# A change to a kernel

A Trainium2 kernel in Tile for eight cores. Each change is traced through the code before it is run; then its result is given, and at the end why.

## The inputs

From the reference program:

~~~python
kernel_name = 'mk_xattn_ffn_d1_seqx_r8_eff607'
~~~

The reference program's inputs, by name, type and shape, before any split over the cores:

~~~text
x: bfloat16 [64, 64, 128]
ctx_1024: bfloat16 [64, 64, 128]
L0_xattn_Wq: bfloat16 [128, 1024]
L0_xattn_Wk: bfloat16 [128, 1024]
L0_xattn_Wv: bfloat16 [128, 1024]
L0_xattn_Wo: bfloat16 [1024, 128]
L0_ffn_scale: bfloat16 [128]
L0_ffn_centroids: bfloat16 [8, 128]
L0_ffn_up_w: bfloat16 [8, 128, 512]
L0_ffn_down_w: bfloat16 [8, 256, 128]
~~~

## The kernel

This version passes the check below.

~~~python
from contextlib import ExitStack
import concourse.bass as bass
from concourse import mybir
F32 = mybir.dt.float32
BF16 = mybir.dt.bfloat16
F16 = mybir.dt.float16
U32 = mybir.dt.uint32
ALU = mybir.AluOpType
ACT = mybir.ActivationFunctionType
AX = mybir.AxisListType
class Plan:
    SLOTS = 8
    def __init__(self):
        self.ops = {}
    def op(self, key, cost, deps, fn, alloc=(), free=(), t=0, at=0.0):
        assert key not in self.ops, key
        for d in deps:
            assert d in self.ops, (key, d)
        self.ops[key] = dict(key=key, cost=cost, deps=list(deps), fn=fn, alloc=tuple(alloc), free=tuple(free), t=t, at=at, n=len(self.ops))
    def order(self, bias):
        ops = self.ops
        level = {k: 0.0 for k in ops}
        users = {k: [] for k in ops}
        for k in reversed(list(ops)):
            o = ops[k]
            level[k] += min(o["cost"].values())
            for d in o["deps"]:
                users[d].append(k)
                level[d] = max(level[d], level[k] + 0.2)
        prio = {k: level[k] + bias * (3 - ops[k]["t"]) for k in ops}
        readers = {}
        for k, o in ops.items():
            for s in o["free"]:
                readers[s] = readers.get(s, 0) + 1
        engine = {}
        done, where, start = {}, {}, {}
        slots = [0.0] * self.SLOTS
        last_free = {}
        waiting = {k: len(o["deps"]) for k, o in ops.items()}
        ready = [k for k in ops if not waiting[k]]
        while ready:
            cands = []
            for k in ready:
                o = ops[k]
                need = len(o["alloc"])
                if need > len(slots):
                    continue
                slot = sorted(slots)[need - 1] if need else 0.0
                best = None
                for e, c in o["cost"].items():
                    b = max([engine.get(e, 0.0), slot, o["at"]] + [done[d] + (0.0 if where[d] == e else 0.2) for d in o["deps"]])
                    if best is None or b + c < best[0]:
                        best = (b + c, b, e)
                cands.append((best[1], best[2], best[0], k))
            assert cands, "no slot"
            first = min(cands)
            near = [c for c in cands if c[1] == first[1] and c[0] <= first[0] + 0.08]
            b, e, f, k = max(near, key=lambda c: (prio[c[3]], -ops[c[3]]["n"]))
            o = ops[k]
            ready.remove(k)
            start[k], done[k], where[k], engine[e] = b, f, e, f
            if o["alloc"]:
                slots = sorted(slots)[len(o["alloc"]):]
            for s in o["free"]:
                readers[s] -= 1
                last_free[s] = max(last_free.get(s, 0.0), f + 0.2)
                if not readers[s]:
                    slots.append(last_free[s])
            for u in users[k]:
                waiting[u] -= 1
                if not waiting[u]:
                    ready.append(u)
        assert len(done) == len(ops)
        self.done, self.start, self.where = done, start, where
        return sorted(ops, key=lambda k: (start[k], ops[k]["n"]))
    def emit(self, nc, bias):
        eng = {"A": nc.scalar, "D": nc.vector, "P": nc.gpsimd, "T": nc.tensor, "S": nc.sync, "-": None}
        for k in self.order(bias):
            self.ops[k]["fn"](eng[self.where[k]])
def input_shard_spec():
    b = (("core_a", "core_b", "hbm"), None, None)
    return {"x": b, "ctx_1024": b}
BIAS = 3.0
def kernel(tc, ins, outs):
    nc = tc.nc
    x, ctx = ins["x"], ins["ctx_1024"]
    out = outs[0]
    with ExitStack() as es:
        cst = es.enter_context(tc.sbuf_pool(name="cst", bufs=1))
        wk = es.enter_context(tc.sbuf_pool(name="wk", bufs=4))
        psum = es.enter_context(tc.psum_pool(name="psum", bufs=8))
        def bank(shape, dt=F32, name="pb"):
            return psum.tile(shape, dt, tag="b", name=name)
        xs = cst.tile([128, 4, 128], BF16, name="xs")
        cs = cst.tile([128, 4, 128], BF16, name="cs")
        wq = cst.tile([128, 1024], BF16, name="wq")
        wkk = cst.tile([128, 1024], BF16, name="wkk")
        wv = cst.tile([128, 1024], BF16, name="wv")
        wo = cst.tile([128, 8, 128], BF16, name="wo")
        upw = cst.tile([128, 8, 512], BF16, name="upw")
        dnw = cst.tile([128, 2, 8, 128], BF16, name="dnw")
        cen = cst.tile([8, 128], BF16, name="cen")
        scl = cst.tile([128, 1], BF16, name="scl")
        nc.sync.dma_start(out=xs[:], in_=x[:, :, :].flatten_outer_dims().rearrange("(t p) d -> p t d", p=128))
        nc.scalar.dma_start(out=cs[:], in_=ctx[:, :, :].flatten_outer_dims().rearrange("(t p) d -> p t d", p=128))
        nc.sync.dma_start(out=wkk[:], in_=ins["L0_xattn_Wk"][:, :])
        nc.sync.dma_start(out=wq[:], in_=ins["L0_xattn_Wq"][:, :])
        nc.sync.dma_start(out=wv[:], in_=ins["L0_xattn_Wv"][:, :])
        nc.sync.dma_start(out=cen[:], in_=ins["L0_ffn_centroids"][:, :])
        nc.sync.dma_start(out=scl[:], in_=ins["L0_ffn_scale"][:].rearrange("(p o) -> p o", o=1))
        nc.sync.dma_start(out=wo[:], in_=ins["L0_xattn_Wo"][:, :].rearrange("(c p) d -> p c d", p=128))
        nc.sync.dma_start(out=upw[:], in_=ins["L0_ffn_up_w"][:, :, :].rearrange("e d h -> d e h"))
        for e in range(8):
            nc.sync.dma_start(out=dnw[:, :, e, :], in_=ins["L0_ffn_down_w"][e, :, :].rearrange("(c p) d -> p c d", p=128))
        identf = cst.tile([128, 128], F32, name="identf")
        ident = cst.tile([128, 128], BF16, name="ident")
        identh = cst.tile([128, 128], F16, name="identh")
        sel = cst.tile([16, 8, 2, 64], BF16, name="sel")
        iota8 = cst.tile([128, 8], U32, name="iota8")
        onef = cst.tile([128, 128], F32, name="onef")
        warm = cst.tile([128, 512], BF16, name="warm")
        neghalf = cst.tile([128, 4], F32, name="neghalf")
        ones2 = cst.tile([128, 2], F16, name="ones2")
        wv4 = wv[:].rearrange("p (j h d) -> p h j d", j=8, h=2)
        cT = cst.tile([128, 4, 128], BF16, name="cT")
        xT = cst.tile([128, 4, 128], F16, name="xT")
        xn = cst.tile([128, 4, 128], F16, name="xn")
        st = cst.tile([128, 4, 6], F32, name="st")
        mv = cst.tile([128, 4, 2], F32, name="mv")
        ve = cst.tile([128, 4], F32, name="ve")
        rstd = cst.tile([128, 4], F32, name="rstd")
        cc = cst.tile([128, 3, 8], F32, name="cc")
        scf = cst.tile([128, 1], F32, name="scf")
        cb = cst.tile([128, 2, 8], F32, name="cb")
        mine = [cst.tile([128, 128], BF16, name=f"mine{t}") for t in range(4)]
        every = [cst.tile([128, 8, 128], BF16, name=f"every{t}") for t in range(4)]
        ov = out[:, :, :].flatten_outer_dims().rearrange("(r t p) d -> t p r d", t=4, p=128)
        es.enter_context(tc.manual_schedule(engines={
            mybir.EngineType.PE, mybir.EngineType.Activation, mybir.EngineType.DVE, mybir.EngineType.Pool}))
        coll = es.enter_context(tc.collective(replica_groups=[list(range(8))], shared_outs=[e[:] for e in every], sems=4))
        P = Plan()
        ps = {}
        def copy(e, out_, in_):
            if e is nc.scalar:
                nc.scalar.copy(out_, in_)
            else:
                e.tensor_copy(out_, in_)
        def setup():
            P.op("dxs", {"-": 0}, [], lambda e: None, at=2.9)
            P.op("dcs", {"-": 0}, [], lambda e: None, at=3.5)
            P.op("dwk", {"-": 0}, [], lambda e: None, at=4.4)
            P.op("dwq", {"-": 0}, [], lambda e: None, at=5.2)
            P.op("dwv", {"-": 0}, [], lambda e: None, at=6.0)
            P.op("dcen", {"-": 0}, [], lambda e: None, at=6.1)
            P.op("dwo", {"-": 0}, [], lambda e: None, at=7.6)
            P.op("dup", {"-": 0}, [], lambda e: None, at=10.8)
            P.op("ddn", {"-": 0}, [], lambda e: None, at=13.7)
            def memsets(e):
                e.memset(onef[:], 1.0)
                e.memset(warm[:], 0.0)
                e.memset(neghalf[:], -0.5)
                e.memset(ones2[:], 0.0)
                e.memset(ones2[0:64, 0:1], 1.0)
                e.memset(ones2[64:128, 1:2], 1.0)
            P.op("ms", {"D": 0.6}, [], memsets)
            P.op("io", {"P": 1.1}, [], lambda e: e.iota(iota8[:], pattern=[[1, 8]], base=0, channel_multiplier=0))
            P.op("idf", {"P": 0.25}, ["ms"], lambda e: e.affine_select(
                out=identf[:], in_=onef[:], pattern=[[-1, 128]], compare_op=ALU.is_equal, fill=0.0, base=0, channel_multiplier=1))
            P.op("sel", {"P": 1.1}, ["idf"], lambda e: e.affine_select(
                out=sel[:], in_=onef[0:16, 0:1].unsqueeze(2).unsqueeze(3).to_broadcast([16, 8, 2, 64]),
                pattern=[[-1, 8], [-8, 2], [0, 64]], compare_op=ALU.is_equal, fill=0.0, base=0, channel_multiplier=1))
            def idents(e):
                e.tensor_copy(ident[:], identf[:])
                e.tensor_copy(identh[:], identf[:])
            P.op("ids", {"D": 0.28}, ["idf"], idents)
            def warmup(e):
                pw = bank([128, 512], F32, "pw")
                for i in range(6):
                    e.matmul(pw[:], lhsT=warm[:, 0:128], rhs=warm[:], start=True, stop=True)
            P.op("warm", {"T": 2.6}, ["ms"], warmup)
            def cT_mm(e):
                pc = ps["pc"] = bank([128, 4, 128], BF16, "pc")
                for t in range(4):
                    e.transpose(pc[:, t, :], cs[:, t, :], ident[:])
            P.op("pc", {"T": 0.4}, ["dcs", "ids"], cT_mm, alloc=["pc"])
            P.op("cT", {"A": 0.48}, ["pc"], lambda e: copy(e, cT[:], ps["pc"][:]), free=["pc"])
            def stats(e):
                for t in range(4):
                    e.bn_stats(out=st[:, t, :], in_=xs[:, t, :])
                for t in range(4):
                    e.bn_aggr(out=mv[:, t, :], in_=st[:, t, :])
                e.tensor_scalar(out=ve[:], in0=mv[:, :, 1], scalar1=1e-5, scalar2=None, op0=ALU.add)
            P.op("st", {"D": 1.15}, ["dxs"], stats)
            P.op("rstd", {"P": 0.75}, ["st", "ms"], lambda e: e.tensor_tensor(out=rstd[:], in0=ve[:], in1=neghalf[:], op=ALU.pow))
            def norm(e):
                for t in range(4):
                    e.tensor_scalar(out=xn[:, t, :], in0=xs[:, t, :], scalar1=mv[:, t, 0:1], scalar2=rstd[:, t : t + 1], op0=ALU.subtract, op1=ALU.mult)
            P.op("xn", {"D": 0.6}, ["rstd"], norm)
            def xT_mm(e):
                px = ps["px"] = bank([128, 4, 128], F16, "px")
                for t in range(4):
                    e.transpose(px[:, t, :], xn[:, t, :], identh[:])
            P.op("px", {"T": 0.3}, ["xn", "ids"], xT_mm, alloc=["px"])
            P.op("xT", {"D": 0.33, "A": 0.48}, ["px"], lambda e: copy(e, xT[:], ps["px"][:]), free=["px"])
            def pcen_mm(e):
                pcen = ps["pcen"] = bank([128, 8], BF16, "pcen")
                e.transpose(pcen[:], cen[:], ident[0:8, 0:8])
            P.op("pcen", {"T": 0.1}, ["dcen", "ids"], pcen_mm, alloc=["pcen"], t=0)
            def cc_v(e):
                e.tensor_copy(scf[:], scl[:])
                e.tensor_copy(cc[:, 2, :], ps["pcen"][:])
                e.tensor_tensor(out=cc[:, 1, :], in0=cc[:, 2, :], in1=cc[:, 2, :], op=ALU.mult)
                e.tensor_scalar(out=cc[:, 0, :], in0=cc[:, 2, :], scalar1=scf[:, 0:1], scalar2=2.0, op0=ALU.mult, op1=ALU.mult)
            P.op("cc", {"D": 0.35}, ["pcen"], cc_v, free=["pcen"], t=0)
            def pcs_mm(e):
                pcs = ps["pcs"] = bank([128, 2, 8], F32, "pcs")
                e.matmul(pcs[:], lhsT=onef[:], rhs=cc[:, 0:2, :], start=True, stop=True)
            P.op("pcs", {"T": 0.15}, ["cc"], pcs_mm, alloc=["pcs"], t=0)
            P.op("cb", {"D": 0.08}, ["pcs"], lambda e: e.tensor_copy(cb[:], ps["pcs"][:]), free=["pcs"], t=0)
        def prog(t):
            T = {}
            def tile(name, shape, dt):
                T[name] = wk.tile(shape, dt, name=name)
            for name, shape, dt in (
                ("KT", [128, 8, 128], F16), ("QT", [128, 8, 128], F16), ("V", [128, 2, 512], F16), ("nm", [128, 16], BF16),
                ("nmT", [16, 128], BF16), ("PT", [128, 8, 128], F16), ("r", [128, 8, 2], F32), ("on", [128, 8, 2, 64], F16),
                ("ot", [128, 8, 128], F16), ("x2", [128, 128], F32), ("s6", [128, 6], F32), ("m2", [128, 2], F32),
                ("v2", [128, 2], F32), ("rs", [128, 2], F32), ("x2T", [128, 128], F32), ("nmean", [128, 1], F32),
                ("s1", [128, 8], F32), ("sc", [128, 8], F32), ("mx8", [128, 8], F32), ("ix8", [128, 8], U32),
                ("maskh", [128, 8], F16), ("xf", [128, 128], F16), ("MI", [128, 8, 128], F16), ("z", [128, 128], F32),
                ("base", [128, 128], F32), ("mxT", [128, 8, 128], F16), ("th", [128, 2, 128], F32), ("u", [128, 2, 128], F32),
                ("h", [128, 2, 128], F16), ("ya", [128, 8, 128], F16),
            ):
                tile(name, shape, dt)
            KT, QT, V, nm, nmT, PT, r, on, ot, x2 = (T[n] for n in "KT QT V nm nmT PT r on ot x2".split())
            s6, m2, v2, rs, x2T, nmean, s1, sc, mx8, ix8 = (T[n] for n in "s6 m2 v2 rs x2T nmean s1 sc mx8 ix8".split())
            maskh, xf, MI, z, base, mxT, th, u, h, ya = (T[n] for n in "maskh xf MI z base mxT th u h ya".split())
            def op(key, cost, deps, fn, alloc=(), free=()):
                dd = [d[1:] if d[0] == "!" else f"{d}.{t}" for d in deps]
                P.op(f"{key}.{t}", cost, dd, fn, [f"{a}.{t}" for a in alloc], [f"{a}.{t}" for a in free], t=t)
            def mk(name, shape, dt=F32):
                b = ps[f"{name}.{t}"] = bank(shape, dt, name)
                return b
            def get(name):
                return ps[f"{name}.{t}"]
            def proj(dst, nm_, w, src, dep):
                for jh in range(2):
                    def mm(e, jh=jh):
                        p = mk(f"{nm_}{jh}", [128, 4, 128])
                        for j in range(4):
                            c = (jh * 4 + j) * 128
                            e.matmul(p[:, j, :], lhsT=w[:, c : c + 128], rhs=src[:, t, :], start=True, stop=True)
                    op(f"{nm_}{jh}", {"T": 0.28}, dep, mm, alloc=[f"{nm_}{jh}"])
                    op(f"e{nm_}{jh}", {"A": 0.48, "D": 0.6}, [f"{nm_}{jh}"],
                       lambda e, jh=jh: copy(e, dst[:, jh * 4 : jh * 4 + 4, :], get(f"{nm_}{jh}")[:]), free=[f"{nm_}{jh}"])
            proj(KT, "pk", wkk, cT, ["!cT", "!dwk"])
            proj(QT, "pq", wq, xT, ["!xT", "!dwq"])
            for b2 in range(2):
                def pv_mm(e, b2=b2):
                    p = mk(f"pv{b2}", [128, 512])
                    for hh in range(2):
                        e.matmul(p[hh * 64 : hh * 64 + 64, :], lhsT=cT[:, t, b2 * 64 : b2 * 64 + 64], rhs=wv4[:, hh, :, :], start=True, stop=True)
                op(f"pv{b2}", {"T": 0.3}, ["!cT", "!dwv"], pv_mm, alloc=[f"pv{b2}"])
                op(f"epv{b2}", {"A": 0.48, "D": 0.6}, [f"pv{b2}"], lambda e, b2=b2: copy(e, V[:, b2, :], get(f"pv{b2}")[:]), free=[f"pv{b2}"])
            def s_mm(e):
                p = [mk("s0", [128, 8, 64]), mk("s1", [128, 8, 64])]
                for j in range(8):
                    for b2 in range(2):
                        for hh in range(2):
                            e.matmul(
                                p[hh][b2 * 64 : b2 * 64 + 64, j, :],
                                lhsT=QT[hh * 64 : hh * 64 + 64, j, b2 * 64 : b2 * 64 + 64],
                                rhs=KT[hh * 64 : hh * 64 + 64, j, b2 * 64 : b2 * 64 + 64],
                                start=True, stop=True,
                            )
            op("s", {"T": 0.4}, ["epk0", "epk1", "epq0", "epq1"], s_mm, alloc=["s0", "s1"])
            for hh in range(2):
                op(f"nm{hh}", {"D": 0.6}, ["s"], lambda e, hh=hh: e.tensor_reduce(
                    out=nm[:, hh * 8 : hh * 8 + 8], in_=get(f"s{hh}")[:], axis=AX.X, op=ALU.max, negate=True), free=[f"s{hh}"])
            op("pn", {"T": 0.08}, ["nm0", "nm1"], lambda e: e.transpose(mk("pn", [16, 128], BF16)[:], nm[:], ident[:]), alloc=["pn"])
            op("nmT", {"D": 0.13, "A": 0.16}, ["pn"], lambda e: copy(e, nmT[:], get("pn")[:]), free=["pn"])
            def st_mm(e):
                p = [mk("st0", [128, 4, 128]), mk("st1", [128, 4, 128])]
                for ji in range(4):
                    for jb in range(2):
                        e.matmul(p[jb][:, ji, :], lhsT=sel[:, jb * 4 + ji, :, :].rearrange("p a b -> p (a b)"), rhs=nmT[:], start=(ji == 0), stop=False, skip_group_check=True)
                for ji in range(4):
                    for b2 in range(2):
                        for hx in range(2):
                            for jb in range(2):
                                hh = hx ^ jb
                                e.matmul(
                                    p[jb][hh * 64 : hh * 64 + 64, ji, b2 * 64 : b2 * 64 + 64],
                                    lhsT=KT[hh * 64 : hh * 64 + 64, jb * 4 + ji, b2 * 64 : b2 * 64 + 64],
                                    rhs=QT[hh * 64 : hh * 64 + 64, jb * 4 + ji, b2 * 64 : b2 * 64 + 64],
                                    start=False, stop=True, skip_group_check=True,
                                )
            op("st", {"T": 1.3}, ["nmT", "!sel"], st_mm, alloc=["st0", "st1"])
            for jb in range(2):
                op(f"PT{jb}", {"A": 0.48}, ["st"], lambda e, jb=jb: e.activation(
                    out=PT[:, jb * 4 : jb * 4 + 4, :], in_=get(f"st{jb}")[:], func=ACT.Exp, scale=0.125), free=[f"st{jb}"])
            def pd_mm(e):
                p = mk("pd", [128, 8, 2])
                for j in range(8):
                    e.matmul(p[:, j, :], lhsT=PT[:, j, :], rhs=ones2[:], start=True, stop=True)
            op("pd", {"T": 0.3}, ["PT0", "PT1"], pd_mm, alloc=["pd"])
            op("r", {"D": 0.17}, ["pd"], lambda e: e.reciprocal(r[:], get("pd")[:]), free=["pd"])
            def o_mm(e):
                p = [mk("o0", [128, 8, 64]), mk("o1", [128, 8, 64])]
                for j in range(8):
                    for b2 in range(2):
                        for hh in range(2):
                            e.matmul(
                                p[hh][b2 * 64 : b2 * 64 + 64, j, :],
                                lhsT=PT[hh * 64 : hh * 64 + 64, j, b2 * 64 : b2 * 64 + 64],
                                rhs=V[hh * 64 : hh * 64 + 64, b2, j * 64 : j * 64 + 64],
                                start=True, stop=True,
                            )
            op("o", {"T": 0.4}, ["PT0", "PT1", "epv0", "epv1", "pd"], o_mm, alloc=["o0", "o1"])
            for hh in range(2):
                op(f"on{hh}", {"D": 0.6}, ["o", "r"], lambda e, hh=hh: e.tensor_tensor(
                    out=on[:, :, hh, :], in0=get(f"o{hh}")[:], in1=r[:, :, hh].unsqueeze(2).to_broadcast([128, 8, 64]), op=ALU.mult), free=[f"o{hh}"])
            for jh in range(2):
                def pot_mm(e, jh=jh):
                    p = mk(f"pot{jh}", [128, 4, 128], F16)
                    for j in range(4):
                        e.transpose(p[:, j, :], on[:, jh * 4 + j, :, :].rearrange("p h d -> p (h d)"), identh[:])
                op(f"pot{jh}", {"T": 0.28}, ["on0", "on1"], pot_mm, alloc=[f"pot{jh}"])
                op(f"ot{jh}", {"D": 0.33, "A": 0.48}, [f"pot{jh}"], lambda e, jh=jh: copy(e, ot[:, jh * 4 : jh * 4 + 4, :], get(f"pot{jh}")[:]), free=[f"pot{jh}"])
            def py_mm(e):
                p = mk("py", [128, 128])
                for j in range(8):
                    e.matmul(p[:], lhsT=ot[:, j, :], rhs=wo[:, j, :], start=(j == 0), stop=(j == 7))
            op("py", {"T": 0.53}, ["ot0", "ot1", "!dwo"], py_mm, alloc=["py"])
            def x2_v(e):
                e.tensor_tensor(out=x2[:], in0=get("py")[:], in1=xs[:, t, :], op=ALU.add)
            op("x2", {"D": 0.2}, ["py"], x2_v, free=["py"])
            def stat2(e):
                e.bn_stats(out=s6[:], in_=x2[:])
                e.bn_aggr(out=m2[:], in_=s6[:])
                e.tensor_scalar(out=v2[:, 0:1], in0=m2[:, 1:2], scalar1=1.0 + 1e-6, scalar2=1e-11, op0=ALU.mult, op1=ALU.add)
                e.tensor_scalar(out=v2[:, 1:2], in0=m2[:, 1:2], scalar1=1e-5, scalar2=None, op0=ALU.add)
            op("stat2", {"D": 0.65}, ["x2"], stat2)
            op("rs", {"P": 0.66}, ["stat2"], lambda e: e.tensor_tensor(out=rs[:], in0=v2[:], in1=neghalf[:, 0:2], op=ALU.pow))
            op("pxt", {"T": 0.2}, ["x2"], lambda e: e.transpose(mk("pxt", [128, 128])[:], x2[:], identf[:]), alloc=["pxt"])
            op("x2T", {"A": 0.16, "D": 0.2}, ["pxt"], lambda e: copy(e, x2T[:], get("pxt")[:]), free=["pxt"])
            op("psr", {"T": 0.1}, ["x2T", "!cc"], lambda e: e.matmul(mk("psr", [128, 8])[:], lhsT=x2T[:], rhs=cc[:, 0, :], start=True, stop=True), alloc=["psr"])
            def nmean_v(e):
                e.tensor_scalar(out=nmean[:], in0=m2[:, 0:1], scalar1=-1.0, scalar2=None, op0=ALU.mult)
            op("nmean", {"D": 0.07}, ["stat2"], nmean_v)
            op("s1", {"D": 0.14}, ["psr", "nmean", "!cb"], lambda e: e.scalar_tensor_tensor(
                out=s1[:], in0=cb[:, 0, :], scalar=nmean[:], in1=get("psr")[:], op0=ALU.mult, op1=ALU.add), free=["psr"])
            def route(e):
                e.scalar_tensor_tensor(out=sc[:], in0=s1[:], scalar=rs[:, 0:1], in1=cb[:, 1, :], op0=ALU.mult, op1=ALU.subtract)
                e.max(out=mx8[:], in_=sc[:])
                e.max_index(out=ix8[:], in_max=mx8[:], in_values=sc[:])
                e.tensor_tensor(out=maskh[:], in0=iota8[:], in1=ix8[:, 0:1].to_broadcast([128, 8]), op=ALU.is_equal)
            op("route", {"D": 0.75}, ["s1", "rs", "!io"], route)
            op("xf", {"D": 0.26}, ["rs"], lambda e: e.tensor_scalar(
                out=xf[:], in0=x2[:], scalar1=m2[:, 0:1], scalar2=rs[:, 0:1], op0=ALU.subtract, op1=ALU.mult))
            op("MI", {"P": 1.05}, ["route"], lambda e: e.affine_select(
                out=MI[:], in_=maskh[:].unsqueeze(2).to_broadcast([128, 8, 128]),
                pattern=[[0, 8], [-1, 128]], compare_op=ALU.is_equal, fill=0.0, base=0, channel_multiplier=1))
            for eh in range(2):
                def pm_mm(e, eh=eh):
                    p = mk(f"pm{eh}", [128, 4, 128], F16)
                    for i in range(4):
                        e.transpose(p[:, i, :], xf[:], MI[:, eh * 4 + i, :])
                op(f"pm{eh}", {"T": 0.28}, ["MI", "xf"], pm_mm, alloc=[f"pm{eh}"])
                def mxT_v(e, eh=eh):
                    o, i = mxT[:, eh * 4 : eh * 4 + 4, :], get(f"pm{eh}")[:]
                    if e is nc.scalar:
                        e.mul(o, i, scf[:, 0:1])
                    else:
                        e.tensor_scalar(out=o, in0=i, scalar1=scf[:, 0:1], scalar2=None, op0=ALU.mult)
                op(f"mxT{eh}", {"D": 0.36, "A": 0.48}, [f"pm{eh}", "!cc"], mxT_v, free=[f"pm{eh}"])
            for g, nm_ in ((1, "pg"), (0, "pa")):
                def pu_mm(e, g=g, nm_=nm_):
                    p = mk(nm_, [128, 2, 128])
                    for c in range(2):
                        cw = (2 * g + c) * 128
                        for i in range(8):
                            e.matmul(p[:, c, :], lhsT=upw[:, i, cw : cw + 128], rhs=mxT[:, i, :], start=(i == 0), stop=(i == 7))
                op(nm_, {"T": 1.06}, ["mxT0", "mxT1", "!dup"], pu_mm, alloc=[nm_])
            op("th", {"A": 0.26}, ["pg"], lambda e: e.activation(out=th[:], in_=get("pg")[:], func=ACT.Tanh, scale=0.5))
            op("u", {"D": 0.34}, ["th"], lambda e: e.scalar_tensor_tensor(
                out=u[:], in0=th[:], scalar=1.0, in1=get("pg")[:], op0=ALU.add, op1=ALU.mult), free=["pg"])
            op("h", {"D": 0.34}, ["u", "pa"], lambda e: e.tensor_tensor(out=h[:], in0=u[:], in1=get("pa")[:], op=ALU.mult), free=["pa"])
            for eh in range(2):
                def dn_mm(e, eh=eh):
                    p = mk(f"yy{eh}", [128, 4, 128])
                    for c in range(2):
                        e.matmul(p[:], lhsT=h[:, c, :], rhs=dnw[:, c, eh * 4 : eh * 4 + 4, :], start=(c == 0), stop=(c == 1))
                op(f"yy{eh}", {"T": 0.53}, ["h", "!ddn"], dn_mm, alloc=[f"yy{eh}"])
                op(f"ya{eh}", {"A": 0.48, "D": 0.6}, [f"yy{eh}"], lambda e, eh=eh: copy(e, ya[:, eh * 4 : eh * 4 + 4, :], get(f"yy{eh}")[:]), free=[f"yy{eh}"])
            def pys_mm(e):
                p = mk("pys", [128, 128])
                for i in range(8):
                    e.matmul(p[:], lhsT=MI[:, i, :], rhs=ya[:, i, :], start=(i == 0), stop=(i == 7))
            op("pys", {"T": 0.53}, ["ya0", "ya1"], pys_mm, alloc=["pys"])
            def base_p(e):
                e.tensor_scalar(out=z[:], in0=x2[:], scalar1=m2[:, 0:1], scalar2=rs[:, 1:2], op0=ALU.subtract, op1=ALU.mult)
                e.tensor_tensor(out=base[:], in0=z[:], in1=x2[:], op=ALU.add)
            op("base", {"P": 1.2}, ["rs"], base_p)
            op("mine", {"D": 0.2}, ["pys", "base"], lambda e: e.scalar_tensor_tensor(
                out=mine[t][:], in0=get("pys")[:], scalar=0.5, in1=base[:], op0=ALU.mult, op1=ALU.add), free=["pys"])
            def send(e):
                inc = coll.remote_dma_broadcast_einops(every[t][:], mine[t][:], remote_sem=coll.sems[t], repeat="R p f -> S p R f")
                coll.wait_inc(coll.sems[t], inc, acquire=[every[t][:]])
                nc.sync.dma_start(out=ov[t], in_=every[t][:])
            op("send", {"P": 0.1}, ["mine"], send)
        setup()
        for t in range(4):
            prog(t)
        P.emit(nc, BIAS)
~~~

## The check

Each version is built for the chip and then run in the instruction-level simulator with its race detector on. The run must end, and the outputs must be finite and agree with the reference within bounds. A version can fail by a data race, a semaphore race, a deadlock, NaN or inf, wrong values, a read of memory that it has not written, or a refusal by the build. The simulator fills memory that was never written with NaN and refuses most reads of bytes that still belong to an earlier tile. Tile gives a tile its slot at its first write; tiles of one tag take their slots in the order in which the code first writes them, while other ready work may be reordered; a deadlock over slots is found when the kernel is built. The race detector takes semaphore waits and drains, with what follows from them, as order. Queue order serves between TensorE's matmuls and transposes, except in the row-tile case below; on another engine it does not order a compute instruction's write after an earlier compute instruction's read, whatever the distance. It also counts as data races, when nothing orders them, two engines on one PSUM bank and 32-partition quadrant, reads included; two matmuls from different row tiles of one tiling mode into one bank and quadrant; and two Pool instructions in which different Q7 cores both read or both write the same 16 partitions, the cores being counted from each operand's start partition. A wait on an engine's compute instruction covers its earlier compute instructions. Most reads of SBUF or PSUM bytes last written under another tensor's name are refused, padding included.

## Change 1, to the kernel above

~~~diff
--- before.py
+++ after.py
@@ -115,7 +115,11 @@
         identf = cst.tile([128, 128], F32, name="identf")
         ident = cst.tile([128, 128], BF16, name="ident")
         identh = cst.tile([128, 128], F16, name="identh")
-        sel = cst.tile([16, 8, 2, 64], BF16, name="sel")
+        selb = cst.tile([128, 8, 128], BF16, name="selb")
+        halfid = cst.tile([128, 2, 64], BF16, name="halfid")
+        idswap = cst.tile([128, 2, 64], F16, name="idswap")
+        wks = cst.tile([128, 8, 2, 64], BF16, name="wks")
+        wqs = cst.tile([128, 8, 2, 64], BF16, name="wqs")
         iota8 = cst.tile([128, 8], U32, name="iota8")
         onef = cst.tile([128, 128], F32, name="onef")
         warm = cst.tile([128, 512], BF16, name="warm")
@@ -145,6 +149,7 @@
                 nc.scalar.copy(out_, in_)
             else:
                 e.tensor_copy(out_, in_)
+        halfid_rows = [halfid[:, b2, :] for b2 in range(2)]
         def setup():
             P.op("dxs", {"-": 0}, [], lambda e: None, at=2.9)
             P.op("dcs", {"-": 0}, [], lambda e: None, at=3.5)
@@ -166,18 +171,34 @@
             P.op("io", {"P": 1.1}, [], lambda e: e.iota(iota8[:], pattern=[[1, 8]], base=0, channel_multiplier=0))
             P.op("idf", {"P": 0.25}, ["ms"], lambda e: e.affine_select(
                 out=identf[:], in_=onef[:], pattern=[[-1, 128]], compare_op=ALU.is_equal, fill=0.0, base=0, channel_multiplier=1))
-            P.op("sel", {"P": 1.1}, ["idf"], lambda e: e.affine_select(
-                out=sel[:], in_=onef[0:16, 0:1].unsqueeze(2).unsqueeze(3).to_broadcast([16, 8, 2, 64]),
-                pattern=[[-1, 8], [-8, 2], [0, 64]], compare_op=ALU.is_equal, fill=0.0, base=0, channel_multiplier=1))
             def idents(e):
                 e.tensor_copy(ident[:], identf[:])
                 e.tensor_copy(identh[:], identf[:])
-            P.op("ids", {"D": 0.28}, ["idf"], idents)
+                for b2 in range(2):
+                    e.tensor_copy(halfid[:, b2, :], ident[:, b2 * 64 : b2 * 64 + 64])
+                    e.tensor_copy(idswap[:, b2, :], ident[:, 64 - b2 * 64 : 128 - b2 * 64])
+            P.op("ids", {"D": 0.6}, ["idf"], idents)
+            def selects(e):
+                for hf in range(2):
+                    for hh in range(2):
+                        c0 = hf * 64 + (hf ^ hh) * 32
+                        e.tensor_copy(
+                            selb[hf * 64 : hf * 64 + 64, :, hh * 64 : hh * 64 + 64],
+                            ident[hf * 64 : hf * 64 + 64, c0 : c0 + 8].unsqueeze(2).to_broadcast([64, 8, 64]))
+            P.op("sel", {"P": 2.2}, ["ids"], selects, at=5.5)
+            def swap(dst, src):
+                def fn(e):
+                    v = src[:].rearrange("p (j h d) -> p j h d", j=8, h=2)
+                    for hf in range(2):
+                        e.tensor_copy(dst[:, :, hf, :], v[:, :, 1 - hf, :])
+                return fn
+            P.op("wks", {"D": 0.45}, ["dwk"], swap(wks, wkk))
+            P.op("wqs", {"D": 0.45}, ["dwq"], swap(wqs, wq))
             def warmup(e):
                 pw = bank([128, 512], F32, "pw")
-                for i in range(6):
+                for i in range(8):
                     e.matmul(pw[:], lhsT=warm[:, 0:128], rhs=warm[:], start=True, stop=True)
-            P.op("warm", {"T": 2.6}, ["ms"], warmup)
+            P.op("warm", {"T": 3.4}, ["ms"], warmup)
             def cT_mm(e):
                 pc = ps["pc"] = bank([128, 4, 128], BF16, "pc")
                 for t in range(4):
@@ -222,12 +243,12 @@
             def tile(name, shape, dt):
                 T[name] = wk.tile(shape, dt, name=name)
             for name, shape, dt in (
-                ("KT", [128, 8, 128], F16), ("QT", [128, 8, 128], F16), ("V", [128, 2, 512], F16), ("nm", [128, 16], BF16),
-                ("nmT", [16, 128], BF16), ("PT", [128, 8, 128], F16), ("r", [128, 8, 2], F32), ("on", [128, 8, 2, 64], F16),
+                ("KT", [128, 8, 2, 64], F16), ("QT", [128, 8, 2, 64], F16), ("V", [128, 2, 512], F16), ("nm", [128, 2, 32], BF16),
+                ("nmT", [128, 64], BF16), ("PT", [128, 8, 2, 64], F16), ("r", [128, 8, 2], F32), ("on", [128, 8, 2, 64], F16),
                 ("ot", [128, 8, 128], F16), ("x2", [128, 128], F32), ("s6", [128, 6], F32), ("m2", [128, 2], F32),
                 ("v2", [128, 2], F32), ("rs", [128, 2], F32), ("x2T", [128, 128], F32), ("nmean", [128, 1], F32),
                 ("s1", [128, 8], F32), ("sc", [128, 8], F32), ("mx8", [128, 8], F32), ("ix8", [128, 8], U32),
-                ("maskh", [128, 8], F16), ("xf", [128, 128], F16), ("MI", [128, 8, 128], F16), ("z", [128, 128], F32),
+                ("maskh", [128, 8], F32), ("xf", [128, 128], F16), ("MI", [128, 8, 128], F16), ("z", [128, 128], F32),
                 ("base", [128, 128], F32), ("mxT", [128, 8, 128], F16), ("th", [128, 2, 128], F32), ("u", [128, 2, 128], F32),
                 ("h", [128, 2, 128], F16), ("ya", [128, 8, 128], F16),
             ):
@@ -235,6 +256,7 @@
             KT, QT, V, nm, nmT, PT, r, on, ot, x2 = (T[n] for n in "KT QT V nm nmT PT r on ot x2".split())
             s6, m2, v2, rs, x2T, nmean, s1, sc, mx8, ix8 = (T[n] for n in "s6 m2 v2 rs x2T nmean s1 sc mx8 ix8".split())
             maskh, xf, MI, z, base, mxT, th, u, h, ya = (T[n] for n in "maskh xf MI z base mxT th u h ya".split())
+            P.op(f"nm0s.{t}", {"P": 0.1}, [], lambda e: e.memset(nm[:], 0.0), t=t)
             def op(key, cost, deps, fn, alloc=(), free=()):
                 dd = [d[1:] if d[0] == "!" else f"{d}.{t}" for d in deps]
                 P.op(f"{key}.{t}", cost, dd, fn, [f"{a}.{t}" for a in alloc], [f"{a}.{t}" for a in free], t=t)
@@ -243,18 +265,20 @@
                 return b
             def get(name):
                 return ps[f"{name}.{t}"]
-            def proj(dst, nm_, w, src, dep):
+            def proj(dst, nm_, w, ws, src, dep):
                 for jh in range(2):
                     def mm(e, jh=jh):
-                        p = mk(f"{nm_}{jh}", [128, 4, 128])
-                        for j in range(4):
-                            c = (jh * 4 + j) * 128
-                            e.matmul(p[:, j, :], lhsT=w[:, c : c + 128], rhs=src[:, t, :], start=True, stop=True)
+                        p = mk(f"{nm_}{jh}", [128, 4, 2, 64])
+                        for b2 in range(2):
+                            for j in range(4):
+                                jj = jh * 4 + j
+                                lhs = ws[:, jj, :, :].rearrange("p h d -> p (h d)") if b2 else w[:, jj * 128 : jj * 128 + 128]
+                                e.matmul(p[:, j, b2, :], lhsT=lhs, rhs=src[:, t, b2 * 64 : b2 * 64 + 64], start=True, stop=True)
                     op(f"{nm_}{jh}", {"T": 0.28}, dep, mm, alloc=[f"{nm_}{jh}"])
                     op(f"e{nm_}{jh}", {"A": 0.48, "D": 0.6}, [f"{nm_}{jh}"],
-                       lambda e, jh=jh: copy(e, dst[:, jh * 4 : jh * 4 + 4, :], get(f"{nm_}{jh}")[:]), free=[f"{nm_}{jh}"])
-            proj(KT, "pk", wkk, cT, ["!cT", "!dwk"])
-            proj(QT, "pq", wq, xT, ["!xT", "!dwq"])
+                       lambda e, jh=jh: copy(e, dst[:, jh * 4 : jh * 4 + 4, :, :], get(f"{nm_}{jh}")[:]), free=[f"{nm_}{jh}"])
+            proj(KT, "pk", wkk, wks, cT, ["!cT", "!wks"])
+            proj(QT, "pq", wq, wqs, xT, ["!xT", "!wqs"])
             for b2 in range(2):
                 def pv_mm(e, b2=b2):
                     p = mk(f"pv{b2}", [128, 512])
@@ -266,43 +290,48 @@
                 p = [mk("s0", [128, 8, 64]), mk("s1", [128, 8, 64])]
                 for j in range(8):
                     for b2 in range(2):
-                        for hh in range(2):
+                        for hf in range(2):
                             e.matmul(
-                                p[hh][b2 * 64 : b2 * 64 + 64, j, :],
-                                lhsT=QT[hh * 64 : hh * 64 + 64, j, b2 * 64 : b2 * 64 + 64],
-                                rhs=KT[hh * 64 : hh * 64 + 64, j, b2 * 64 : b2 * 64 + 64],
+                                p[hf][b2 * 64 : b2 * 64 + 64, j, :],
+                                lhsT=QT[hf * 64 : hf * 64 + 64, j, b2, :],
+                                rhs=KT[hf * 64 : hf * 64 + 64, j, b2, :],
                                 start=True, stop=True,
                             )
             op("s", {"T": 0.4}, ["epk0", "epk1", "epq0", "epq1"], s_mm, alloc=["s0", "s1"])
             for hh in range(2):
-                op(f"nm{hh}", {"D": 0.6}, ["s"], lambda e, hh=hh: e.tensor_reduce(
-                    out=nm[:, hh * 8 : hh * 8 + 8], in_=get(f"s{hh}")[:], axis=AX.X, op=ALU.max, negate=True), free=[f"s{hh}"])
-            op("pn", {"T": 0.08}, ["nm0", "nm1"], lambda e: e.transpose(mk("pn", [16, 128], BF16)[:], nm[:], ident[:]), alloc=["pn"])
+                op(f"nm{hh}", {"D": 0.6}, ["s", "nm0s"], lambda e, hh=hh: e.tensor_reduce(
+                    out=nm[:, hh, 0:8], in_=get(f"s{hh}")[:], axis=AX.X, op=ALU.max, negate=True), free=[f"s{hh}"])
+            def pn_mm(e):
+                p = mk("pn", [128, 64])
+                for hf in range(2):
+                    for b2 in range(2):
+                        c = hf * 64 + b2 * 32
+                        e.matmul(p[c : c + 32, :], lhsT=nm[:, hf, :], rhs=halfid_rows[b2], start=True, stop=True)
+            op("pn", {"T": 0.1}, ["nm0", "nm1", "!ids"], pn_mm, alloc=["pn"])
             op("nmT", {"D": 0.13, "A": 0.16}, ["pn"], lambda e: copy(e, nmT[:], get("pn")[:]), free=["pn"])
             def st_mm(e):
-                p = [mk("st0", [128, 4, 128]), mk("st1", [128, 4, 128])]
-                for ji in range(4):
-                    for jb in range(2):
-                        e.matmul(p[jb][:, ji, :], lhsT=sel[:, jb * 4 + ji, :, :].rearrange("p a b -> p (a b)"), rhs=nmT[:], start=(ji == 0), stop=False, skip_group_check=True)
-                for ji in range(4):
-                    for b2 in range(2):
-                        for hx in range(2):
-                            for jb in range(2):
-                                hh = hx ^ jb
-                                e.matmul(
-                                    p[jb][hh * 64 : hh * 64 + 64, ji, b2 * 64 : b2 * 64 + 64],
-                                    lhsT=KT[hh * 64 : hh * 64 + 64, jb * 4 + ji, b2 * 64 : b2 * 64 + 64],
-                                    rhs=QT[hh * 64 : hh * 64 + 64, jb * 4 + ji, b2 * 64 : b2 * 64 + 64],
-                                    start=False, stop=True, skip_group_check=True,
-                                )
-            op("st", {"T": 1.3}, ["nmT", "!sel"], st_mm, alloc=["st0", "st1"])
+                p = [mk("st0", [128, 8, 64]), mk("st1", [128, 8, 64])]
+                for j in range(8):
+                    for hf in range(2):
+                        e.matmul(p[hf][:, j, :], lhsT=selb[hf * 64 : hf * 64 + 64, j, :], rhs=nmT[hf * 64 : hf * 64 + 64, :],
+                                 start=(j == 0), stop=False, skip_group_check=True)
+                for j in range(8):
+                    for hh in range(2):
+                        for hf in range(2):
+                            e.matmul(
+                                p[hf][hh * 64 : hh * 64 + 64, j, :],
+                                lhsT=KT[hf * 64 : hf * 64 + 64, j, hf ^ hh, :],
+                                rhs=QT[hf * 64 : hf * 64 + 64, j, hf ^ hh, :],
+                                start=False, stop=True, skip_group_check=True,
+                            )
+            op("st", {"T": 0.7}, ["nmT", "!sel"], st_mm, alloc=["st0", "st1"])
             for jb in range(2):
                 op(f"PT{jb}", {"A": 0.48}, ["st"], lambda e, jb=jb: e.activation(
-                    out=PT[:, jb * 4 : jb * 4 + 4, :], in_=get(f"st{jb}")[:], func=ACT.Exp, scale=0.125), free=[f"st{jb}"])
+                    out=PT[:, :, jb, :], in_=get(f"st{jb}")[:], func=ACT.Exp, scale=0.125), free=[f"st{jb}"])
             def pd_mm(e):
                 p = mk("pd", [128, 8, 2])
                 for j in range(8):
-                    e.matmul(p[:, j, :], lhsT=PT[:, j, :], rhs=ones2[:], start=True, stop=True)
+                    e.matmul(p[:, j, :], lhsT=PT[:, j, :, :].rearrange("p h q -> p (h q)"), rhs=ones2[:], start=True, stop=True)
             op("pd", {"T": 0.3}, ["PT0", "PT1"], pd_mm, alloc=["pd"])
             op("r", {"D": 0.17}, ["pd"], lambda e: e.reciprocal(r[:], get("pd")[:]), free=["pd"])
             def o_mm(e):
@@ -310,9 +339,10 @@
                 for j in range(8):
                     for b2 in range(2):
                         for hh in range(2):
+                            hf = b2 ^ hh
                             e.matmul(
-                                p[hh][b2 * 64 : b2 * 64 + 64, j, :],
-                                lhsT=PT[hh * 64 : hh * 64 + 64, j, b2 * 64 : b2 * 64 + 64],
+                                p[hh][hf * 64 : hf * 64 + 64, j, :],
+                                lhsT=PT[hh * 64 : hh * 64 + 64, j, hf, :],
                                 rhs=V[hh * 64 : hh * 64 + 64, b2, j * 64 : j * 64 + 64],
                                 start=True, stop=True,
                             )
@@ -324,7 +354,8 @@
                 def pot_mm(e, jh=jh):
                     p = mk(f"pot{jh}", [128, 4, 128], F16)
                     for j in range(4):
-                        e.transpose(p[:, j, :], on[:, jh * 4 + j, :, :].rearrange("p h d -> p (h d)"), identh[:])
+                        e.transpose(p[0:64, j, :], on[:, jh * 4 + j, 0, :], identh[:])
+                        e.transpose(p[64:128, j, :], on[:, jh * 4 + j, 1, :], idswap[:].rearrange("p h d -> p (h d)"))
                 op(f"pot{jh}", {"T": 0.28}, ["on0", "on1"], pot_mm, alloc=[f"pot{jh}"])
                 op(f"ot{jh}", {"D": 0.33, "A": 0.48}, [f"pot{jh}"], lambda e, jh=jh: copy(e, ot[:, jh * 4 : jh * 4 + 4, :], get(f"pot{jh}")[:]), free=[f"pot{jh}"])
             def py_mm(e):
@@ -358,15 +389,22 @@
             op("route", {"D": 0.75}, ["s1", "rs", "!io"], route)
             op("xf", {"D": 0.26}, ["rs"], lambda e: e.tensor_scalar(
                 out=xf[:], in0=x2[:], scalar1=m2[:, 0:1], scalar2=rs[:, 0:1], op0=ALU.subtract, op1=ALU.mult))
-            op("MI", {"P": 1.05}, ["route"], lambda e: e.affine_select(
-                out=MI[:], in_=maskh[:].unsqueeze(2).to_broadcast([128, 8, 128]),
-                pattern=[[0, 8], [-1, 128]], compare_op=ALU.is_equal, fill=0.0, base=0, channel_multiplier=1))
+            for eh in range(2):
+                def mi(e, eh=eh):
+                    if e is nc.gpsimd:
+                        e.affine_select(
+                            out=MI[:, eh * 4 : eh * 4 + 4, :], in_=maskh[:, eh * 4 : eh * 4 + 4].unsqueeze(2).to_broadcast([128, 4, 128]),
+                            pattern=[[0, 4], [-1, 128]], compare_op=ALU.is_equal, fill=0.0, base=0, channel_multiplier=1)
+                    else:
+                        for i in range(eh * 4, eh * 4 + 4):
+                            e.tensor_scalar(out=MI[:, i, :], in0=identh[:], scalar1=maskh[:, i : i + 1], scalar2=None, op0=ALU.mult)
+                op(f"MI{eh}", {"P": 0.55, "D": 0.45}, ["route", "!ids"], mi)
             for eh in range(2):
                 def pm_mm(e, eh=eh):
                     p = mk(f"pm{eh}", [128, 4, 128], F16)
                     for i in range(4):
                         e.transpose(p[:, i, :], xf[:], MI[:, eh * 4 + i, :])
-                op(f"pm{eh}", {"T": 0.28}, ["MI", "xf"], pm_mm, alloc=[f"pm{eh}"])
+                op(f"pm{eh}", {"T": 0.28}, [f"MI{eh}", "xf"], pm_mm, alloc=[f"pm{eh}"])
                 def mxT_v(e, eh=eh):
                     o, i = mxT[:, eh * 4 : eh * 4 + 4, :], get(f"pm{eh}")[:]
                     if e is nc.scalar:
~~~

### Trace

1. The diff, in order.
   - Tiles: `sel` goes. `selb` [128,8,128], `halfid`, `idswap`, `wks` and `wqs` arrive in `cst`, about 7 KiB per partition.
   - `halfid_rows` holds two APs.
   - `ids` gains four DVE copies. `sel` becomes four Pool copies on partition halves. `wks`/`wqs` are DVE copies. Warmup runs 8 matmuls.
   - `KT`, `QT`, `PT`, `nm`, `nmT` and `maskh` change shape or dtype. `nm0s` is a Pool memset.
   - `proj`, `s_mm`, `pn_mm`, `st_mm`, `PT`, `pd`, `o_mm` and `pot` are re-indexed.
   - `MI` splits into `MI0`/`MI1` on Pool or DVE.
   - No semaphore, collective or pool tag "b" count changes.

2. `proj`. For b2=0 the lhsT is `w[:, jj*128 : ...]`; for b2=1 it is `wks`, filled by `dst[:, :, hf, :]` from `v[:, :, 1 - hf, :]`. So row half hf of `KT[:, j, b2, :]` holds head hf^b2 of batch b2. The bank is 4·2·64 fp32 = 2 KiB, exactly one bank. Eight matmuls use start=True on disjoint columns, and nothing accumulates, so cleared bits do no harm. "!wks" orders both copies ahead in the plan, and there plain `w` is covered because "wks" itself depends on "dwk".

3. `s_mm`. Does one bank see two row tiles? `p[hf]` takes operands only from rows hf*64, so s0 sees row tile 0 and s1 sees row tile 64. First trip j=0,b2=0,hf=0: partitions 0-63 of s0. Last trip j=7,b2=1,hf=1: partitions 64-127 of s1. No sharing.

4. `nm` and `pn`. The reduce writes `nm[:, hh, 0:8]`, yet `pn_mm` reads all 32 columns through `lhsT=nm[:, hf, :]`. Are columns 8-31 ever unwritten? `e.memset(nm[:], 0.0)` is a dependency ("nm0s") of both reduces and covers the tile. Outputs start at c = 0, 32, 64, 96, each 32 columns with K=128: four column tiles, one row tile, disjoint quadrants. Row hf*64+b2*32+j of `pn` becomes nm[b2*64+q, hf, j]. `halfid` comes from `ids`, named as a dependency.

5. `st_mm`. `selb[hf half, j, hh block]` copies ident column c0+j, where c0 = hf*64+(hf^hh)*32. For hf=1, hh=0, j=3 this picks row 99, which is batch 1, head 0. The KT product at hf=1, hh=0 uses slot b2=1, whose rows in half 1 hold head 0: agreement. For hf=0, hh=1, j=7 row 39 is batch 1, head 1, and slot 1 in half 0 holds head 1: agreement. start at j==0 clears the bank's bits in all four quadrants, later j columns overwrite, and the KT matmuls add. Row tile hf alone writes bank st{hf}, so the row-tile rule holds here as well.

6. `PT`, `pd`, `o`. PT[hh*64+k, j, hf, q] is head hh, batch hf^hh. `pd` gives its sum at row hf*64+q, column hh. `o_mm` with hf=b2^hh reads V of batch b2 and writes rows hf*64: the same layout as `r`. Bank o{hh} sees row tile hh only.

7. `pot`. Head 0 of `on` is in batch order and uses identh. Head 1 has batches swapped; idswap columns 0-63 are ident columns 64-127, so row 64+c lands at column c. Outputs are [64,128] at partitions 0 and 64, and F16 throughout. Values are right, and pairs of F16 elements are aligned.

8. `MI`. `maskh` F32 [128,1] is a pointer scalar for the DVE form; the Pool form broadcasts it. Either yields identity times mask. `pm{eh}` waits `MI{eh}`; the later reader `pys` depends through `ya` on both halves. Exact 0/1 products; closed.

9. Slots. Allocation lists per operation keep their names and counts; the emitted order remains the plan's, where `slots` bounds live banks at 8. `nm0s` first-writes `nm.t`, four tiles against bufs=4. No new wait arises over slots.

10. Pool neighbours of the new `selects`. For hf=1 the operands are `selb[64:128, ...]` and `ident[64:128, ...]`. With cores counted from the operand's start partition, core 0 takes 64-79 and core 3 takes 112-127. Every other Pool instruction starts at partition 0 on 128 partitions, so core 4 takes 64-79 there. The stated check counts it as a race when different cores both read, or both write, the same 16 partitions with nothing ordering the instructions.

11. Which Pool instructions are unordered with the hf=1 copies? `sel` depends only on `ids`, a DVE operation that follows `idf`; its wait covers `idf` and earlier Pool work. In the plan `st` starts at about 3.1 and ends about 4.25, so `rstd` runs on Pool from about 4.45 to 5.2, while `sel` has `at=5.5`. Queue order is therefore `rstd`, then `sel`. `rstd` reads `ve[:]` and `neghalf[:]` and writes `rstd[:]` on all 128 partitions. Its completion is waited on by `xn` on DVE, which does not lead back to `sel`; `ids` is planned at about 1.85, before `st`. So no semaphore stands between `rstd` and the hf=1 copies.

12. Does Pool queue order close this? The Trainium skill's GPSIMD reference says consecutive Pool instructions are not a barrier between the Q7 cores: one core may begin its next share while others still work. Core 0 can start the hf=1 copy on partitions 64-79 while core 4 is still in `rstd` there. The bytes differ (`ve` against `ident`, `rstd` against `selb`), so Tile has no ordinary overlap from which to draw a wait. The rule as stated names partitions, not bytes, and includes read against read, so it applies. An `nm0s` memset queued after `idf` would be exposed similarly.

13. After `sel`: `rs.0` is reached through `st.0`, which waits "!sel" on TensorE, then DVE; that order is carried by semaphores. Within `selects`, hf=0 and hf=1 touch different partitions, and the two hh copies use the same cores.

14. Weighing. Indexing, softmax shift, row tiles, initialised bytes and operand rules all close. What remains is the Pool pair `rstd` and `selects` with hf=1, unordered on the planned schedule. The doubt is whether the detector requires shared bytes, or whether Tile adds a wait for such pairs; the printed lines show neither. The forecast is a data race between these Pool instructions.

Verdict before the run: it fails with a data race (chance of passing: 42 in 100).

### Result

The version passed the check.

## Why change 1 passed

A near version was refused by the build:

~~~text
AssertionError: matmul: the stationary operand (lhsT) lowers to [[1024, 128], [512, 2], [1, 64]], which must be a [K, M] pattern with exactly one free dimension (got 3 dims including the partition dim); slice or rearrange lhsT so its free dims merge (the compiler back end: "RHS AP can only have one free dimension")
~~~

From that version to this one:

~~~diff
--- before.py
+++ after.py
@@ -245,5 +245,5 @@
             for name, shape, dt in (
                 ("KT", [128, 8, 2, 64], F16), ("QT", [128, 8, 2, 64], F16), ("V", [128, 2, 512], F16), ("nm", [128, 2, 32], BF16),
-                ("nmT", [128, 64], BF16), ("PT", [128, 2, 8, 64], F16), ("r", [128, 8, 2], F32), ("on", [128, 8, 2, 64], F16),
+                ("nmT", [128, 64], BF16), ("PT", [128, 8, 2, 64], F16), ("r", [128, 8, 2], F32), ("on", [128, 8, 2, 64], F16),
                 ("ot", [128, 8, 128], F16), ("x2", [128, 128], F32), ("s6", [128, 6], F32), ("m2", [128, 2], F32),
                 ("v2", [128, 2], F32), ("rs", [128, 2], F32), ("x2T", [128, 128], F32), ("nmean", [128, 1], F32),
@@ -328,9 +328,9 @@
             for jb in range(2):
                 op(f"PT{jb}", {"A": 0.48}, ["st"], lambda e, jb=jb: e.activation(
-                    out=PT[:, jb, :, :], in_=get(f"st{jb}")[:], func=ACT.Exp, scale=0.125), free=[f"st{jb}"])
+                    out=PT[:, :, jb, :], in_=get(f"st{jb}")[:], func=ACT.Exp, scale=0.125), free=[f"st{jb}"])
             def pd_mm(e):
                 p = mk("pd", [128, 8, 2])
                 for j in range(8):
-                    e.matmul(p[:, j, :], lhsT=PT[:, :, j, :], rhs=ones2[:], start=True, stop=True)
+                    e.matmul(p[:, j, :], lhsT=PT[:, j, :, :].rearrange("p h q -> p (h q)"), rhs=ones2[:], start=True, stop=True)
             op("pd", {"T": 0.3}, ["PT0", "PT1"], pd_mm, alloc=["pd"])
             op("r", {"D": 0.17}, ["pd"], lambda e: e.reciprocal(r[:], get("pd")[:]), free=["pd"])
@@ -343,5 +343,5 @@
                             e.matmul(
                                 p[hh][hf * 64 : hf * 64 + 64, j, :],
-                                lhsT=PT[hh * 64 : hh * 64 + 64, hf, j, :],
+                                lhsT=PT[hh * 64 : hh * 64 + 64, j, hf, :],
                                 rhs=V[hh * 64 : hh * 64 + 64, b2, j * 64 : j * 64 + 64],
                                 start=True, stop=True,
~~~

The place the near version shows to be fragile is the stationary operand of `pd_mm`. A code rule in the builder, quoted by its message, allows `lhsT` exactly one free dimension. With `PT` as [128, 2, 8, 64], `PT[:, :, j, :]` stepped 512 between the two halves and 1 inside 64 elements. That is the refused `[[1024, 128], [512, 2], [1, 64]]`.

In this version `PT` is [128, 8, 2, 64]. `PT[:, j, :, :].rearrange("p h q -> p (h q)")` steps 64 between halves of 64 elements, so the two dims merge into one run of 128. The other two edits follow the layout: the exponential writes `PT[:, :, jb, :]`, and `o_mm` reads `PT[hh * 64 : hh * 64 + 64, j, hf, :]`. Column hf*64+q therefore feeds the same row of `pd` and of `o{hh}`.

`ws[:, jj, :, :]` merges for the same reason. Banks `p[hf]` and `p[hh]` each see only one 64-row tile, which closes the row-tile risk.

For the Pool pair the trace feared, the run reports no race. The plan queues `rstd` first, but no printed line makes the hf=1 copies wait for it, so the protection there is not shown; a wait added by the build is possible, but not run separately. The pass settles nothing about that pair on a chip.

The trace in hindsight. Steps 11, 12 and 14 went wrong; step 13 holds. Step 11 found no semaphore in the printed dependencies between `rstd` and the hf=1 half of `selects`, and step 12 assumed that Tile adds none because the bytes differ. The plan's `deps` only choose order and engine; they are not the waits of the built program. So their silence could not make a race certain. Step 14 admitted this doubt and still ranked the race first. The core numbers of step 10 are right, and the hazard itself is real on trn2.

Step 6 checked the values of `pd` but never counted the free dims of its `lhsT`, where the near version was refused. The shape `[128, 8, 2, 64]` and the `rearrange` show the merge before any run.

Step 1's "about 7 KiB" is 6,656 bytes added, less 2,048 for `sel`: 4,608 bytes net.

To carry over. When a change reorders a tile's axes, write out the steps of each matmul's `lhsT` slice and check that its free dims merge into one. A planner's dependency list alone does not show which waits the built program lacks.
